# A change to a kernel

A Trainium2 kernel in Tile for eight cores. Each change is traced through the code before it is run; then its result is given, and at the end why.

## The inputs

From the reference program:

~~~python
kernel_name = 'mk_flamingo_gated_d1_seqx_r4_896e5e'
~~~

The reference program's inputs, by name, type and shape, before any split over the cores:

~~~text
x: bfloat16 [32, 256, 256]
ctx_1024: bfloat16 [32, 256, 256]
g_xattn: bfloat16 [1]
g_ffn: bfloat16 [1]
L0_xattn_Wq: bfloat16 [256, 256]
L0_xattn_bq: bfloat16 [256]
L0_xattn_Wk: bfloat16 [256, 256]
L0_xattn_bk: bfloat16 [256]
L0_xattn_Wv: bfloat16 [256, 256]
L0_xattn_bv: bfloat16 [256]
L0_xattn_Wo: bfloat16 [256, 256]
L0_xattn_bo: bfloat16 [256]
L0_ffn_w_gate: bfloat16 [768, 256]
L0_ffn_w_up: bfloat16 [768, 256]
L0_ffn_w_down: bfloat16 [256, 768]
~~~

## The kernel

This version passes the check below. Lines that stand in the diff are not repeated here, as marked.

~~~python
import numpy as np
import ml_dtypes
import concourse.bass as bass
from concourse import mybir
from concourse.kernels.custom_comms.operand import get_peer_info
from concourse.libnrt import PhysicalAddress, logical_to_physical_core_id
F32 = mybir.dt.float32
BF = mybir.dt.bfloat16
I16 = mybir.dt.int16
U16 = mybir.dt.uint16
I8 = mybir.dt.int8
ALU = mybir.AluOpType
ACTF = mybir.ActivationFunctionType
AX = mybir.AxisListType
G8 = [list(range(8))]
W = 178
QMAX = 32767.0
def input_shard_spec():
    c = ("core_a", "core_b", "hbm")
    return {"x": (c, None, None), "ctx_1024": (c, None, None), "L0_ffn_w_gate": (c, None), "L0_ffn_w_up": (c, None), "L0_ffn_w_down": (None, c)}
def _consts():
    bf = ml_dtypes.bfloat16
    p = np.arange(128)
    ident = np.eye(128)
    perm = np.zeros((128, 128))
    perm[p, p ^ 8] = 1.0
    inv = 1.0 / 10000.0 ** (np.arange(0, 16, 2) / 16.0)
    f = np.arange(256)[:, None] * inv[None, :]
    emb = np.concatenate([f, f], -1)
    cos, sin = np.cos(emb).T, np.sin(emb).T
    sin = sin * np.where(np.arange(16) < 8, -1.0, 1.0)[:, None]
    cos, sin = np.tile(cos, (8, 1)), np.tile(sin, (8, 1))
    j = np.arange(W)
    m0 = (np.abs(p[:, None] - j[None]) <= 50)
    m1 = (np.abs(p[:, None] + 50 - j[None]) <= 50)
    mneg = np.where(np.concatenate([m0, m1], 1), 0.0, -240000.0)
# ... lines 37 to 43 stand in the diff
def kernel(tc, ins, outs):
    nc = tc.nc
    V, S, P, T = nc.vector, nc.scalar, nc.gpsimd, nc.tensor
    out = outs[0]
    pid = nc.sync.partition_id()
    big_np, f32_np = _consts()
    cb_d = nc.inline_tensor(big_np, name="cbig")
    cf_d = nc.inline_tensor(f32_np, name="cf32")
    NB = big_np.shape[1]
    with tc.sbuf_pool(name="c", bufs=1) as cp, tc.sbuf_pool(name="w", bufs=3) as wp, tc.psum_pool(name="ps", bufs=1) as pp:
        n = [0]
        def bigps(dt=F32, cols=1024):
            n[0] += 1
            return pp.tile([128, cols], dt, name=f"b{n[0]}", tag="big", bufs=3)
        def sps(shape, dt=F32):
            n[0] += 1
            return pp.tile(shape, dt, name=f"s{n[0]}", tag="g", bufs=2)
        table = [None, None]
        def act(o, i, f, **kw):
            r = S.activation(o, i, f, **kw)
            tc.add_manual_dep(r.ins, table[0].ins.name, mybir.DependencyInfo(mybir.DependencyClass.NoSync, mybir.DependencyReason.DATA), reason="act table")
            table[1] = r
            return r
        def load_table(name):
            r = S.preload_act_table_set(name)
            if table[1] is not None:
                tc.add_manual_dep(r.ins, table[1].ins.name, mybir.DependencyInfo(mybir.DependencyClass.NoSync, mybir.DependencyReason.DATA), reason="act table")
            table[0] = r
        g2 = cp.tile([128, 2], BF, name="g2")
        xt = cp.tile([128, 8, 256], BF, name="xt")
        ct = cp.tile([128, 8, 256], BF, name="ct", tag="L2")
        wn = cp.tile([128, 4, 2, 256], BF, name="wn")
        cb = cp.tile([128, NB], BF, name="cb")
        cf = cp.tile([128, 130], F32, name="cf")
        b6 = cp.tile([6, 128], BF, name="b6")
        bo = cp.tile([128, 256], BF, name="bo")
        wff = cp.tile([128, 704], BF, name="wff")
        def lw(i, k):
            nc.scalar.dma_start(out=wn[:, i], in_=ins["L0_xattn_" + k].rearrange("(c p) f -> p c f", p=128))
        def lx(dst, k, h):
            nc.sync.dma_start(out=dst[:, 4 * h : 4 * h + 4], in_=ins[k][2 * h : 2 * h + 2].rearrange("b (h p) f -> p (b h) f", p=128))
        lx(xt, "x", 0)
        lw(0, "Wk")
        nc.sync.dma_start(out=cb[:, 0:256], in_=cb_d[:, 0:256])
        lw(1, "Wq")
        lx(ct, "ctx_1024", 0)
        for i, k in enumerate(("bk", "bq", "bv")):
            nc.gpsimd.dma_start(out=b6[2 * i : 2 * i + 2, :], in_=ins["L0_xattn_" + k].rearrange("(c p) -> c p", p=128))
        nc.sync.dma_start(out=cb[:, 256:], in_=cb_d[:, 256:])
        lw(2, "Wv")
        nc.sync.dma_start(out=cf[:], in_=cf_d[:, :])
        lx(xt, "x", 1)
        lx(ct, "ctx_1024", 1)
        lw(3, "Wo")
        load_table("natural_log_exp_and_others")
        vp = cp.tile([128, 8, 8, 2, 32], BF, name="vp", tag="L1")
        V.memset(vp[:], 0.0)
        V.memset(wff[96:128, 0:512], 0.0)
        for i, k in enumerate(("g_xattn", "g_ffn")):
            nc.gpsimd.dma_start(out=g2[:, i : i + 1], in_=ins[k][:].partition_broadcast(128))
        nc.gpsimd.dma_start(out=bo[:], in_=ins["L0_xattn_bo"][:].partition_broadcast(128))
        for i, k in enumerate(("w_gate", "w_up")):
            nc.gpsimd.dma_start(out=wff[0:96, i * 256 : i * 256 + 256], in_=ins["L0_ffn_" + k][:, :])
        nc.gpsimd.dma_start(out=wff[:, 512:704].rearrange("p (c f) -> p c f", f=96), in_=ins["L0_ffn_w_down"].rearrange("(c p) f -> p c f", p=128))
        ident, perm = cb[:, 0:128], cb[:, 128:256]
        tab = cb[:, 256:768].rearrange("p (v f) -> p v f", v=2)
        mneg = cb[:, 768 : 768 + 2 * W]
        ones2 = cb[:, 768 + 2 * W : 768 + 2 * W + 64].rearrange("p (a b) -> p a b", a=2)
        mask = cb[:, 832 + 2 * W : 832 + 4 * W]
        identf, me = cf[:, 0:128], cf[:, 128:130]
        onesf = cp.tile([1, 128], F32, name="onesf")
        V.memset(onesf[:], 1.0)
        wT = cp.tile([128, 4, 2, 2, 256], BF, name="wT")
        def wtrans(i, eng):
            nv = 2 if i < 2 else 1
            ps = sps([128, nv * 512], BF)
            for v in range(nv):
                for kc in range(2):
                    for oc in range(2):
                        o = v * 512 + kc * 256 + oc * 128
                        T.transpose(ps[:, o : o + 128], wn[:, i, oc, kc * 128 : kc * 128 + 128], perm if v else ident)
            eng(wT[:, i, 0:nv].rearrange("p v k f -> p (v k f)"), ps[:])
        cT = cp.tile([128, 2, 1024], BF, name="cT", tag="L4")
        xT = cp.tile([128, 2, 1024], BF, name="xT")
        def trans_half(src, dst, h, eng):
            ps = sps([128, 2, 512], BF)
            for kc in range(2):
# ... lines 131 to 137 stand in the diff
            rs = cp.tile([128, nt], F32, name=f"rs{n[0]}")
            for t in range(nt):
# ... lines 140 to 147 stand in the diff
        wtrans(0, S.copy)
        trans_half(ct, cT, 0, S.copy)
        layernorm(xt, xn, 0, 4)
        wtrans(1, V.tensor_copy)
        bps = sps([128, 6], BF)
        T.transpose(bps[:], b6[:], ident[0:6, 0:6])
        bcol = cp.tile([128, 6], BF, name="bcol")
        V.tensor_copy(bcol[:], bps[:])
        bps2 = sps([128, 8])
        T.matmul(bps2[:, 0:4], lhsT=ident, rhs=bcol[:, 0:4], start=True, stop=True)
        T.matmul(bps2[:, 4:8], lhsT=perm, rhs=bcol[:, 0:4], start=True, stop=True)
        bias = cp.tile([128, 2, 4], F32, name="bias")
# ... lines 160 to 166 stand in the diff
            hs = slice(h * 512, h * 512 + 512)
            ps = bigps()
# ... lines 169 to 180 stand in the diff
            d = dst[:, blk, hs]
            last_add[0] = V.tensor_add(d.rearrange("p (a b) -> p a b", a=2), t[:, 0], t[:, 1])
            if i == 0:
                for par in range(2):
                    (P if h else V).tensor_scalar(out=kE[:, par, blk, hs], in0=d, scalar1=me[:, par : par + 1], scalar2=1.0, op0=ALU.mult, op1=ALU.mult)
        def vproj(t0):
            ps = sps([128, 2, 256])
            for t in range(2):
                for kc in range(2):
                    T.matmul(ps[:, t], lhsT=cT[:, kc, (t0 + t) * 128 : (t0 + t) * 128 + 128], rhs=wT[:, 2, 0, kc], start=kc == 0, stop=kc == 1)
            p5 = ps[:].rearrange("p t (a b d) -> p t a b d", b=2, d=16)
            for par in range(2):
# ... lines 193 to 198 stand in the diff
                on_pe = par == 0 or b >= 2
                for rg in range(4 if on_pe else 0):
                    o = (rg % 2) * 512
                    T.matmul(tiles[rg // 2][:, o : o + 2 * W], lhsT=ident, rhs=mneg, start=True, stop=False, skip_group_check=True)
                for kt in range(2):
                    for rg in range(4):
                        o = (rg % 2) * 512 + kt * W
                        T.matmul(
                            tiles[rg // 2][:, o : o + W],
                            lhsT=kE[32 * rg : 32 * rg + 32, par, blk, b * 256 + kt * 128 : b * 256 + kt * 128 + 128],
                            rhs=qT[32 * rg : 32 * rg + 32, blk, b * 256 + kt * 78 : b * 256 + kt * 78 + W],
# ... lines 210 to 219 stand in the diff
            for par in range(2):
                for kt in range(2):
                    for vd in range(2):
                        for rg in range(4):
                            T.matmul(
                                pv[32 * rg : 32 * rg + 32, vd * 256 + kt * 78 : vd * 256 + kt * 78 + W],
                                lhsT=ones2[:, par] if vd else vp[:, b * 2 + kt, blk * 4 + rg, par],
                                rhs=pex[b, blk, par, rg // 2][:, rg % 2, kt * W : kt * W + W],
                                start=(par == 0 and kt == 0 and vd == 0),
                                stop=(par == 1 and kt == 1 and vd == 1),
# ... lines 230 to 239 stand in the diff
        x1 = cp.tile([128, 8, 256], F32, name="x1")
# ... lines 241 to 247 stand in the diff
                for blk in range(2):
# ... lines 249 to 255 stand in the diff
            ps = sps([128, 2, 256], BF)
            for kc in range(2):
                for u in range(2):
                    T.transpose(ps[:, kc, u * 128 : u * 128 + 128], xn2[:, t + u, kc * 128 : kc * 128 + 128], ident)
            S.copy(xnT[:, :, b * 256 : b * 256 + 256], ps[:])
        qk(0, 0, 0, True)
        qk(0, 0, 1, True)
        trans_half(xn, xT, 0, V.tensor_copy)
        qk(1, 0, 0, True)
        wtrans(2, S.copy)
        qk(1, 0, 1, True)
        scores(0, 0)
        vproj(0)
        layernorm(xt, xn, 4, 4)
        trans_half(ct, cT, 1, V.tensor_copy)
        scores(0, 1)
        vproj(2)
        e2 = cp.tile([128, 2], F32, name="e2")
        V.tensor_scalar(out=e2[:], in0=g2[:], scalar1=2.0, scalar2=60.0, op0=ALU.mult, op1=ALU.min)
        act(e2[:], e2[:], ACTF.Exp)
        V.tensor_scalar_add(e2[:], e2[:], 1.0)
        V.reciprocal(e2[:], e2[:])
        V.tensor_scalar(out=th[:], in0=e2[:], scalar1=-2.0, scalar2=1.0, op0=ALU.mult, op1=ALU.add)
        pvs(0, 0)
        trans_half(xn, xT, 1, V.tensor_copy)
        qk(0, 1, 0, True)
        scores(1, 0)
        pvs(0, 1)
        wtrans(3, V.tensor_copy)
        ps = sps([128, 256])
        for kc in range(2):
            T.matmul(ps[:], lhsT=bcol[:, 4 + kc : 5 + kc].to_broadcast([128, 128]), rhs=wT[:, 3, 0, kc], start=kc == 0, stop=kc == 1)
        V.tensor_tensor(out=tbo[:], in0=ps[:], in1=bo[:], op=ALU.add)
        V.tensor_scalar(out=tbo[:], in0=tbo[:], scalar1=th[:, 0:1], scalar2=None, op0=ALU.mult)
        P.tensor_tensor(out=xb[:], in0=xt[:], in1=tbo[:].unsqueeze(1).to_broadcast([128, 8, 256]), op=ALU.add)
        qk(1, 1, 0, True)
        scores(1, 1)
        pvs(1, 0)
        qk(0, 1, 1, True)
        oproj(0)
        vproj(4)
        scores(2, 0)
        pvs(1, 1)
        qk(1, 1, 1, True)
        xtrans(0)
        oproj(1)
        sblk = cp.tile([128, 22], F32, name="sblk")
        sinv = cp.tile([128, 22], F32, name="sinv")
        wq8 = cp.tile([128, 22, 32], I8, name="wq8")
        wdq = cp.tile([128, 704], BF, name="wdq")
        w3 = wff[:].rearrange("p (b k) -> p b k", k=32)
        first = V.tensor_reduce(out=sblk[:], in_=w3, axis=AX.X, op=ALU.max, apply_absolute_value=True)
        V.tensor_scalar(out=sblk[:], in0=sblk[:], scalar1=1.0 / 7.0, scalar2=1e-12, op0=ALU.mult, op1=ALU.max)
        V.reciprocal(sinv[:], sblk[:])
        V.tensor_tensor(out=wq8[:], in0=w3, in1=sinv[:].unsqueeze(2).to_broadcast([128, 22, 32]), op=ALU.mult)
        V.tensor_tensor(out=wdq[:].rearrange("p (b k) -> p b k", k=32), in0=wq8[:], in1=sblk[:].unsqueeze(2).to_broadcast([128, 22, 32]), op=ALU.mult)
        tc.add_manual_dep(first.ins, last_add[0].ins.name, mybir.DependencyInfo(mybir.DependencyClass.NoSync, mybir.DependencyReason.DATA), reason="order")
        vproj(6)
        scores(2, 1)
        pvs(2, 0)
        xtrans(1)
        scores(3, 0)
        pvs(2, 1)
        sgu_w = cp.tile([128, 4, 96], BF, name="sgu_w")
        sd_w = cp.tile([16, 1536], BF, name="sd_w")
        wgu = cp.tile([128, 4, 8, 96], BF, name="wgu")
        wdT = cp.tile([128, 6, 256], BF, name="wdT")
        ps = sps([128, 4, 96], BF)
        for i in range(4):
            T.transpose(ps[:, i], wdq[0:96, i * 128 : i * 128 + 128], ident[0:96, 0:96])
        V.tensor_copy(sgu_w[:], ps[:])
        for hf in range(2):
            ps = sps([16, 768], BF)
            for c in range(3):
                for oc in range(2):
                    o = 512 + oc * 96
                    T.transpose(ps[:, c * 256 + oc * 128 : c * 256 + oc * 128 + 128], wdq[:, o : o + 96].rearrange("p (j c) -> p c j", c=6)[:, 3 * hf + c], ident)
            V.tensor_copy(sd_w[:, hf * 768 : hf * 768 + 768], ps[:])
        wd2 = wdT[:].rearrange("p c f -> p (c f)")
        with tc.collective(replica_groups=G8, shared_outs=[wgu[:], wd2], sems=2) as cc:
            r1, r2 = cc.sems
            i1 = cc.remote_dma_broadcast_einops(wgu[:], sgu_w[:], remote_sem=r1, repeat="R p a f -> S p a R f")
            i2 = cc.remote_dma_broadcast_einops(wd2, sd_w[:], remote_sem=r2, repeat="R j f -> S (R j) f")
            cc.wait_inc(r1, i1, acquire=[wgu[:]])
            cc.wait_inc(r2, i2, acquire=[wd2])
        oproj(2)
        scores(3, 1)
        pvs(3, 0)
        pvs(3, 1)
        oproj(3)
        xtrans(2)
        load_table("exp_and_others")
        xtrans(3)
        def after(x, y):
            tc.add_manual_dep(x.ins, y.ins.name, mybir.DependencyInfo(mybir.DependencyClass.NoSync, mybir.DependencyReason.DATA), reason="order")
        def gsend(loc, k):
            nm = f"gm{n[0]}"
            n[0] += 1
            ev = cp.tile([128, 8, k], F32, name=nm + "e")
            lm = cp.tile([128, k], F32, name=nm + "l")
            with tc.collective(replica_groups=G8, shared_outs=[ev[:]], sems=1) as cc:
                (recv,) = cc.sems
                inc = cc.remote_dma_broadcast_einops(ev[:], loc[:], remote_sem=recv, repeat="R p f -> S p R f")
                cc.wait_inc(recv, inc, acquire=[ev[:]])
# ... lines 360 to 365 stand in the diff
            for i in range(k):
                T.transpose(ps[:, i], lm[:, i : i + 1], identf)
            V.tensor_reduce(out=row[:], in_=ps[:], axis=AX.X, op=ALU.max)
# ... lines 369 to 403 stand in the diff
                for h in range(2):
                    T.matmul(ps[:, h * 512 : h * 512 + 512], lhsT=wgu[:, i * 2 + kc].rearrange("p r f -> p (r f)").rearrange("p (m c) -> p c m", c=6)[:, c], rhs=xq[:, kc, h * 512 : h * 512 + 512], start=kc == 0, stop=kc == 1)
            S.copy(gb[:, i, c], ps[:])
# ... lines 407 to 479 stand in the diff
        g_u = gsend(redmax(stm[1][:], "l4"), 1)
        for c in range(3, 6):
# ... lines 482 to 505 stand in the diff
                act(uq[:, c], gb[:, 1, c], ACTF.Identity, scale=cu[:])
            else:
                P.tensor_scalar(out=uq[:, c], in0=gb[:, 1, c], scalar1=cu[:], scalar2=1.0, op0=ALU.mult, op1=ALU.mult)
        def product(c):
            V.tensor_tensor(out=pb[:, c], in0=hq[:, c], in1=uq[:, c], op=ALU.mult)
# ... lines 511 to 523 stand in the diff
        for c in range(3):
            uquant(c)
        for c in range(3):
            hquant(c + 3)
            product(c)
            uquant(c + 3)
        for c in range(3, 6):
# ... lines 531 to 537 stand in the diff
        V.tensor_tensor(out=co[:], in0=fp[:], in1=iso[:], op=ALU.mult)
        V.tensor_tensor(out=to[:], in0=so[:], in1=th[:, 1:2], op=ALU.mult)
        oi = hb[:].bitcast(I16)
        oq = cp.tile([128, 6, 1024], BF, name="oq", tag="L1")
        res = cp.tile([128, 8, 256], BF, name="res", tag="L3")
        every = cp.tile([128, 4, 8, 2, 256], BF, name="every", tag="L5")
        for t in range(4):
            hs = slice(t * 256, t * 256 + 256)
            for c in (0, 3):
                V.tensor_scalar(out=oi[:, c : c + 3, hs], in0=pb[:, c : c + 3, hs], scalar1=co[:], scalar2=None, op0=ALU.mult)
            S.copy(oq[:, 0:3, hs], oi[:, 0:3, hs])
            V.tensor_copy(oq[:, 3:6, hs], oi[:, 3:6, hs])
            for u in range(2):
                ps = sps([128, 256])
                for i, c in enumerate((3, 4, 5, 0, 1, 2)):
                    T.matmul(ps[:], lhsT=oq[:, c, (2 * t + u) * 128 : (2 * t + u) * 128 + 128], rhs=wdT[:, c], start=i == 0, stop=i == 5)
                V.scalar_tensor_tensor(out=res[:, 2 * t + u], in0=ps[:], scalar=to[:], in1=x1[:, 2 * t + u], op0=ALU.mult, op1=ALU.add)
        with tc.collective(replica_groups=G8, shared_outs=[every[:]], sems=4) as cc:
            for arm in tc.SwitchCoreId([mybir.EngineType.Pool], n=256):
                rank = arm.logical % 8
                phys = [PhysicalAddress.from_phys(logical_to_physical_core_id(arm.logical - rank + r, arm.node_id_4), node_id=arm.node_id_4) for r in range(8)]
                if rank:
                    info = get_peer_info(phys[rank], phys[0])
                    for t in range(4):
                        cc.remote_dma(every[:, t, rank], res[:, 2 * t : 2 * t + 2], remote_sem=cc.sems[t], pid=info.peer_pid, routing_id=info.peer_routing_id, dma_engine_mask=info.peer_dma_mask)
                else:
                    cc.wait_entry_barrier(synchronizes=[every[:]])
                    total = sum(get_peer_info(phys[r], phys[0]).peer_dma_mask.bit_count() for r in range(1, 8))
                    for t in range(4):
                        cc.wait_inc(cc.sems[t], total, acquire=[every[:, t]])
        with tc.If(pid == 0):
            for t in range(4):
                nc.sync.dma_start(out=out[t].rearrange("(h p) f -> p h f", p=128), in_=res[:, 2 * t : 2 * t + 2])
                for h in range(2):
                    nc.sync.dma_start(out=out[:, :, :].rearrange("(r t) (h p) f -> t h p r f", t=4, p=128)[t, h, :, 1:8], in_=every[:, t, 1:8, h])
~~~

## The check

Each version is built for the chip and then run in the instruction-level simulator with its race detector on. The run must end, and the outputs must be finite and agree with the reference within bounds. A version can fail by a data race, a semaphore race, a deadlock, NaN or inf, wrong values, a read of memory that it has not written, or a refusal by the build. The simulator fills memory that was never written with NaN and refuses most reads of bytes that still belong to an earlier tile. Tile gives a tile its slot at its first write; tiles of one tag take their slots in the order in which the code first writes them, while other ready work may be reordered; a deadlock over slots is found when the kernel is built. The race detector takes semaphore waits and drains, with what follows from them, as order. Queue order serves between TensorE's matmuls and transposes, except in the row-tile case below; on another engine it does not order a compute instruction's write after an earlier compute instruction's read, whatever the distance. It also counts as data races, when nothing orders them, two engines on one PSUM bank and 32-partition quadrant, reads included; two matmuls from different row tiles of one tiling mode into one bank and quadrant; and two Pool instructions in which different Q7 cores both read or both write the same 16 partitions, the cores being counted from each operand's start partition. A wait on an engine's compute instruction covers its earlier compute instructions. Most reads of SBUF or PSUM bytes last written under another tensor's name are refused, padding included.

## Change 1, to the kernel above

~~~diff
--- before.py
+++ after.py
@@ -37,7 +37,7 @@
     ones = np.zeros((128, 2, 32))
     ones[:, 0, :16] = 1
     ones[:, 1, 16:] = 1
-    big = np.concatenate([ident, perm, cos, sin, mneg, ones.reshape(128, 64), m0, m1], 1).astype(bf)
+    big = np.concatenate([ident, perm, cos, sin, mneg, ones.reshape(128, 64), m0 * 3.3e38, m1 * 3.3e38], 1).astype(bf)
     me = ((p // 16) % 2 == 0)
     f32 = np.concatenate([ident, np.stack([me, ~me], 1)], 1).astype(np.float32)
     return np.ascontiguousarray(big), np.ascontiguousarray(f32)
@@ -131,7 +131,9 @@
                 for t in range(4):
                     T.transpose(ps[:, kc, t * 128 : t * 128 + 128], src[:, 4 * h + t, kc * 128 : kc * 128 + 128], ident)
             eng(dst[:, :, h * 512 : h * 512 + 512], ps[:])
-        def layernorm(src, dst, t0, nt):
+        half = cp.tile([128, 2], F32, name="half")
+        V.memset(half[:], -0.5)
+        def layernorm(src, dst, t0, nt, slow=False):
             n[0] += 1
             st = cp.tile([128, nt, 6], F32, name=f"st{n[0]}")
             mv = cp.tile([128, nt, 2], F32, name=f"mv{n[0]}")
@@ -140,8 +142,11 @@
                 V.bn_stats(st[:, t], src[:, t0 + t])
                 V.bn_aggr(mv[:, t], st[:, t])
             V.tensor_scalar_add(rs[:], mv[:, :, 1], 1e-5)
-            act(rs[:], rs[:], ACTF.Ln)
-            act(rs[:], rs[:], ACTF.Exp, scale=-0.5)
+            if slow:
+                P.tensor_tensor(out=rs[:], in0=rs[:], in1=half[:, 0:nt], op=ALU.pow)
+            else:
+                act(rs[:], rs[:], ACTF.Ln)
+                act(rs[:], rs[:], ACTF.Exp, scale=-0.5)
             for t in range(nt):
                 V.tensor_scalar(out=dst[:, t0 + t], in0=src[:, t0 + t], scalar1=mv[:, t, 0:1], scalar2=rs[:, t : t + 1], op0=ALU.subtract, op1=ALU.mult)
         xn = cp.tile([128, 8, 256], BF, name="xn", tag="L3")
@@ -160,7 +165,7 @@
         V.tensor_copy(bias[:].rearrange("p a b -> p (a b)"), bps2[:])
         kqT = cp.tile([128, 2, 2, 1024], BF, name="kqT", tag="L7")
         kT, qT = kqT[:, 0], kqT[:, 1]
-        kE = cp.tile([128, 2, 2, 1024], BF, name="kE", tag="L6")
+        kE = cp.tile([128, 2, 2, 1024], BF, name="kE")
         last_add = [None]
         def qk(i, h, blk, on_act):
             src, dst = ((cT, kT), (xT, qT))[i]
@@ -169,12 +174,13 @@
             for v in range(2):
                 for kc in range(2):
                     T.matmul(ps[:, v * 512 : v * 512 + 512], lhsT=wT[:, i, v, kc, blk * 128 : blk * 128 + 128], rhs=src[:, kc, hs], start=kc == 0, stop=kc == 1)
-            t = wp.tile([128, 2, 2, 256], BF, name="t", bufs=3)
+            n[0] += 1
+            tk = wp.tile([128, 2, 2, 2, 256], BF, name=f"tk{n[0]}", tag="A", bufs=3)
+            t, kb = tk[:, 0], tk[:, 1]
             if on_act:
-                kb = wp.tile([128, 2, 2, 256], BF, name="kb", bufs=3)
                 for v in range(2):
                     act(kb[:, v], ps[:, v * 512 : v * 512 + 512].rearrange("p (a b) -> p a b", a=2), ACTF.Identity, bias=bias[:, v, i * 2 + blk : i * 2 + blk + 1])
-                V.tensor_tensor(out=t[:], in0=kb[:], in1=tab.unsqueeze(2).to_broadcast([128, 2, 2, 256]), op=ALU.mult)
+                V.tensor_tensor(out=t, in0=kb, in1=tab.unsqueeze(2).to_broadcast([128, 2, 2, 256]), op=ALU.mult)
             else:
                 for v in range(2):
                     V.scalar_tensor_tensor(out=t[:, v], in0=ps[:, v * 512 : v * 512 + 512].rearrange("p (a b) -> p a b", a=2), scalar=bias[:, v, i * 2 + blk : i * 2 + blk + 1], in1=tab[:, v].unsqueeze(1).to_broadcast([128, 2, 256]), op0=ALU.add, op1=ALU.mult)
@@ -193,6 +199,7 @@
                 V.tensor_copy(vp[:, t0 : t0 + 2, :, par, par * 16 : par * 16 + 16], p5[:, :, :, par])
         oT = cp.tile([128, 2, 1024], BF, name="oT")
         pex = {}
+        gd = cp.tile([128, 8], F32, name="gd")
         def scores(b, blk):
             for par in range(2):
                 tiles = [bigps(), bigps()]
@@ -210,10 +217,11 @@
                             start=not on_pe, stop=kt == 1 or not on_pe, skip_group_check=True,
                         )
                 for rp in range(2):
-                    e = wp.tile([128, 2, 2 * W], BF, name="e", bufs=10)
-                    act(e[:], tiles[rp][:].rearrange("p (a b) -> p a b", a=2)[:, :, 0 : 2 * W], ACTF.Exp, scale=0.25)
+                    n[0] += 1
+                    e = wp.tile([128, 1024], BF, name=f"e{n[0]}", tag="E", bufs=10)[:, 0 : 4 * W].rearrange("p (a b) -> p a b", a=2)
+                    act(e, tiles[rp][:].rearrange("p (a b) -> p a b", a=2)[:, :, 0 : 2 * W], ACTF.Exp, scale=0.25)
                     if not on_pe:
-                        V.tensor_tensor(out=e[:], in0=e[:], in1=mask.unsqueeze(1).to_broadcast([128, 2, 2 * W]), op=ALU.mult)
+                        V.tensor_tensor(out=e, in0=e, in1=mask.unsqueeze(1).to_broadcast([128, 2, 2 * W]), op=ALU.min)
                     pex[b, blk, par, rp] = e
         def pvs(b, blk):
             pv = sps([128, 512])
@@ -230,10 +238,12 @@
                                 skip_group_check=True,
                                 tile_position=(0, 32 * rg),
                             )
-            ln = wp.tile([128, 256], F32, name="ln")
+            ln = wp.tile([128, 256], F32, name="ln", bufs=2)
+            ri = wp.tile([128, 256], F32, name="ri", bufs=2)
             act(ln[:], pv[:, 256:512], ACTF.Ln)
-            act(ln[:], ln[:], ACTF.Exp, scale=-1.0)
-            V.tensor_tensor(out=oT[:, blk, b * 256 : b * 256 + 256], in0=pv[:, 0:256], in1=ln[:], op=ALU.mult)
+            act(ri[:], ln[:], ACTF.Exp, scale=-1.0)
+            V.tensor_tensor(out=oT[:, blk, b * 256 : b * 256 + 256], in0=pv[:, 0:256], in1=ri[:], op=ALU.mult)
+            V.tensor_reduce(out=gd[:, 2 * b + blk : 2 * b + blk + 1], in_=ln[:], axis=AX.X, op=ALU.max, apply_absolute_value=True)
         xb = cp.tile([128, 8, 256], F32, name="xb")
         tbo = cp.tile([128, 256], F32, name="tbo")
         th = cp.tile([128, 2], F32, name="th")
@@ -241,7 +251,7 @@
         xn2 = cp.tile([128, 8, 256], BF, name="xn2")
         xnT = cp.tile([128, 2, 1024], BF, name="xnT")
         st1 = cp.tile([128, 4], F32, name="st1")
-        def oproj(b):
+        def oproj(b, slow=False):
             t = 2 * b
             ps = sps([128, 2, 256])
             for u in range(2):
@@ -249,7 +259,46 @@
                     T.matmul(ps[:, u], lhsT=oT[:, blk, (t + u) * 128 : (t + u) * 128 + 128], rhs=wT[:, 3, 0, blk], start=blk == 0, stop=blk == 1)
             for u in range(2):
                 V.scalar_tensor_tensor(out=x1[:, t + u], in0=ps[:, u], scalar=th[:, 0:1], in1=xb[:, t + u], op0=ALU.mult, op1=ALU.add)
-            layernorm(x1, xn2, t, 2)
+            layernorm(x1, xn2, t, 2, slow)
+        def slow_attention(b):
+            for blk in range(2):
+                for qt in range(2):
+                    pv = sps([128, 128])
+                    for rg in range(4):
+                        for par in range(2):
+                            r = slice(32 * rg, 32 * rg + 32)
+                            ps = sps([128, W])
+                            k0 = b * 256 + 78 * qt
+                            q0 = b * 256 + 128 * qt
+                            T.matmul(ps[:], lhsT=qT[r, blk, q0 : q0 + 128], rhs=kE[r, par, blk, k0 : k0 + W], start=True, stop=True)
+                            n[0] += 1
+                            sf = wp.tile([128, 1024], F32, name=f"a{n[0]}", tag="A", bufs=3)
+                            ew = wp.tile([128, 1024], BF, name=f"e{n[0]}", tag="E", bufs=10)
+                            s = sf[:, 0:W]
+                            mx, sm = sf[:, 200:201], sf[:, 201:202]
+                            V.scalar_tensor_tensor(out=s, in0=mneg[:, qt * W : qt * W + W], scalar=1e25, in1=ps[:], op0=ALU.mult, op1=ALU.add)
+                            V.tensor_reduce(out=mx, in_=s, axis=AX.X, op=ALU.max)
+                            V.tensor_scalar(out=s, in0=s, scalar1=mx, scalar2=None, op0=ALU.subtract)
+                            S.activation(s, s, ACTF.Exp, scale=0.25)
+                            V.tensor_reduce(out=sm, in_=s, axis=AX.X, op=ALU.add)
+                            V.reciprocal(sm, sm)
+                            V.memset(ew[:, 0:256], 0.0)
+                            V.tensor_scalar(out=ew[:, 78 * qt : 78 * qt + W], in0=s, scalar1=sm, scalar2=None, op0=ALU.mult)
+                            pt = bigps(BF, 2048)
+                            for kt in range(2):
+                                T.transpose(pt[:, kt * 128 : kt * 128 + 128], ew[:, kt * 128 : kt * 128 + 128], ident)
+                            V.tensor_copy(ew[:, 256:512], pt[:, 0:256])
+                            for kt in range(2):
+                                T.matmul(
+                                    pv[r, :],
+                                    lhsT=vp[:, b * 2 + kt, blk * 4 + rg, par],
+                                    rhs=ew[:, 256 + kt * 128 : 384 + kt * 128],
+                                    start=(par == 0 and kt == 0),
+                                    stop=(par == 1 and kt == 1),
+                                    skip_group_check=True,
+                                    tile_position=(0, 32 * rg),
+                                )
+                    V.tensor_copy(oT[:, blk, b * 256 + qt * 128 : b * 256 + qt * 128 + 128], pv[:])
         def xtrans(b):
             t = 2 * b
             V.tensor_reduce(out=st1[:, b : b + 1], in_=xn2[:, t : t + 2].rearrange("p a b -> p (a b)"), axis=AX.X, op=ALU.max, apply_absolute_value=True)
@@ -360,6 +409,7 @@
             return nm, ev, lm, k
         def gfinish(g):
             nm, ev, lm, k = g
+            n[0] += 1
             V.tensor_reduce(out=lm[:], in_=ev[:].rearrange("p r k -> p k r"), axis=AX.X, op=ALU.max)
             row = cp.tile([1, k], F32, name=nm + "r")
             ps = sps([1, k, 128])
@@ -369,35 +419,53 @@
             ps2 = sps([128, k])
             T.matmul(ps2[:], lhsT=onesf[:], rhs=row[:], start=True, stop=True)
             return ps2
-        def gmax(loc, k):
-            return gfinish(gsend(loc, k))
-        sc = lambda nm: cp.tile([128, 1], F32, name=nm)
+        tiny = {}
+        def sc(nm, dt=F32, k=1):
+            if nm not in tiny:
+                tiny[nm] = cp.tile([128, k], dt, name=nm)
+            return tiny[nm]
         def ts(o, i, s1, s2, op0, op1):
-            V.tensor_scalar(out=o[:], in0=i, scalar1=s1, scalar2=s2, op0=op0, op1=op1)
-        def absmax(src, acc, nm="ab"):
-            ab = wp.tile([128, 1024], BF, name=nm, bufs=2 if nm == "ab" else 1)
+            return V.tensor_scalar(out=o[:], in0=i, scalar1=s1, scalar2=s2, op0=op0, op1=op1)
+        def scratch(dt=BF):
+            n[0] += 1
+            return wp.tile([128, 1024], dt, name=f"e{n[0]}", tag="E", bufs=10)
+        def rowmax(src, acc, op=ALU.max):
+            ab = scratch()
+            return V.tensor_scalar(out=ab[:], in0=src, scalar1=1.0, scalar2=None, op0=ALU.mult, op1=op, accum_out=acc)
+        def absmax(src, acc):
+            ab = scratch()
             first = V.tensor_scalar(out=ab[:].bitcast(U16), in0=src.bitcast(U16), scalar1=0x7FFF, scalar2=None, op0=ALU.bitwise_and)
             return first, V.tensor_scalar(out=ab[:], in0=ab[:], scalar1=1.0, scalar2=None, op0=ALU.mult, op1=ALU.max, accum_out=acc)
         def redmax(st, nm):
             l = sc(nm)
             V.tensor_reduce(out=l[:], in_=st, axis=AX.X, op=ALU.max)
             return l
-        gx = gfinish(gsend(redmax(st1[:], "l1"), 1))
-        sx, isx = sc("sx"), sc("isx")
-        ts(sx, gx[:], 1.0 / QMAX, 1e-12, ALU.mult, ALU.max)
-        V.reciprocal(isx[:], sx[:])
         xi = cp.tile([128, 2, 1024], I16, name="xi", tag="L2")
         xq = cp.tile([128, 2, 1024], BF, name="xq", tag="L4")
-        for h in range(2):
-            hs = slice(h * 512, h * 512 + 512)
-            r = V.tensor_scalar(out=xi[:, :, hs], in0=xnT[:, :, hs], scalar1=isx[:], scalar2=None, op0=ALU.mult)
-            if h:
-                after(r, prev)
-            prev = V.tensor_copy(xq[:, :, hs], xi[:, :, hs])
+        lx1 = sc("lx1", k=2)
+        gxs = sc("gxs", k=2)
+        def quant_x():
+            V.tensor_reduce(out=lx1[:, 0:1], in_=st1[:], axis=AX.X, op=ALU.max)
+            gx = gfinish(gsend(lx1, 2))
+            sx, isx = sc("sx"), sc("isx")
+            ts(sx, gx[:, 0:1], 1.0 / QMAX, 1e-12, ALU.mult, ALU.max)
+            V.reciprocal(isx[:], sx[:])
+            V.tensor_copy(gxs[:], gx[:])
+            prev = None
+            for h in range(2):
+                hs = slice(h * 512, h * 512 + 512)
+                r = V.tensor_scalar(out=xi[:, :, hs], in0=xnT[:, :, hs], scalar1=isx[:], scalar2=None, op0=ALU.mult)
+                if prev is not None:
+                    after(r, prev)
+                prev = V.tensor_copy(xq[:, :, hs], xi[:, :, hs])
         gb = cp.tile([128, 2, 6, 1024], BF, name="gb", tag="L5")
         gq = gb[:, 0].bitcast(I16)
         uq = gb[:, 1].bitcast(I16)
         stm = [cp.tile([128, 6], F32, name=f"stm{i}") for i in range(4)]
+        sqa = cp.tile([128, 4, 1024], U16, name="sqa", tag="L7")
+        hb = cp.tile([128, 6, 1024], BF, name="hb", tag="L6")
+        pb = hb
+        hq = hb[:].bitcast(I16)
         def project(i, c):
             ps = bigps()
             for kc in range(2):
@@ -407,73 +475,71 @@
         ucl = [None]
         def scales(g, nm):
             s, inv, c = sc(nm + "s"), sc(nm + "i"), sc(nm + "c")
-            ts(s, g[:], sx[:], 1.0 / QMAX, ALU.mult, ALU.mult)
+            ts(s, g[:], sc("sx")[:], 1.0 / QMAX, ALU.mult, ALU.mult)
             ts(s, s[:], 1e-12, None, ALU.max, ALU.bypass)
             V.reciprocal(inv[:], s[:])
-            ucl[0] = V.tensor_scalar(out=c[:], in0=inv[:], scalar1=sx[:], scalar2=None, op0=ALU.mult)
+            ucl[0] = ts(c, inv[:], sc("sx")[:], None, ALU.mult, ALU.bypass)
             return s, c
-        st2 = cp.tile([128, 2], F32, name="st2")
-        def signed(src, acc, op):
-            ab = wp.tile([128, 1024], BF, name="ab", bufs=2)
-            V.tensor_scalar(out=ab[:], in0=src, scalar1=1.0, scalar2=None, op0=ALU.mult, op1=op, accum_out=acc)
-        def ha_scale(g, c_src):
+        def ha_scale(g):
+            sh, ish, ch, fh = sc("sh"), sc("ish"), sc("ch"), sc("fh")
             ts(sh, g[:], fh[:], 1.0 / QMAX, ALU.mult, ALU.mult)
             ts(sh, sh[:], 1e-12, None, ALU.max, ALU.bypass)
             V.reciprocal(ish[:], sh[:])
             V.tensor_tensor(out=ch[:], in0=fh[:], in1=ish[:], op=ALU.mult)
-        for c in range(6):
-            project(0, c)
-            signed(gb[:, 0, c], stm[0][:, c : c + 1], ALU.max)
-            signed(gb[:, 0, c], stm[2][:, c : c + 1], ALU.min)
-        V.tensor_reduce(out=st2[:, 0:1], in_=stm[0][:], axis=AX.X, op=ALU.max)
-        V.tensor_reduce(out=st2[:, 1:2], in_=stm[2][:], axis=AX.X, op=ALU.min)
-        ts(st2[:, 1:2], st2[:, 1:2], -1.0, None, ALU.mult, ALU.bypass)
-        g_g = gsend(st2, 2)
+        def gate_phase():
+            for c in range(6):
+                project(0, c)
+                rowmax(gb[:, 0, c], stm[0][:, c : c + 1])
+                rowmax(gb[:, 0, c], stm[2][:, c : c + 1], ALU.min)
+            st2 = sc("st2", k=2)
+            V.tensor_reduce(out=st2[:, 0:1], in_=stm[0][:], axis=AX.X, op=ALU.max)
+            V.tensor_reduce(out=st2[:, 1:2], in_=stm[2][:], axis=AX.X, op=ALU.min)
+            V.tensor_scalar(out=st2[:, 1:2], in0=st2[:, 1:2], scalar1=-1.0, scalar2=None, op0=ALU.mult)
+            return gsend(st2, 2)
+        def gate_scales(g_g):
+            gg = gfinish(g_g)
+            gm2, gmx = sc("gm2", k=2), sc("gmx")
+            V.tensor_copy(gm2[:], gg[:])
+            V.tensor_tensor(out=gmx[:], in0=gm2[:, 0:1], in1=gm2[:, 1:2], op=ALU.max)
+            sg, cg = scales(gmx, "g")
+            ts(sc("hsg"), sg[:], 0.5, None, ALU.mult, ALU.bypass)
+            ts(sc("fh"), sg[:], 1.0 / 65536.0, None, ALU.mult, ALU.bypass)
+        def sigmoid_q(c, hold=None):
+            tt = wp.tile([128, 1024], F32, name=f"a{n[0]}", tag="A", bufs=3)
+            n[0] += 1
+            act(tt[:], gq[:, c], ACTF.Tanh, scale=sc("hsg")[:])
+            sq = scratch(U16)[:] if hold is None else hold
+            P.tensor_scalar(out=sq, in0=tt[:], scalar1=32768.0, scalar2=32768.0, op0=ALU.mult, op1=ALU.add)
+            return sq
+        def gquant(c):
+            return V.tensor_scalar(out=gq[:, c], in0=gb[:, 0, c], scalar1=sc("gc")[:], scalar2=None, op0=ALU.mult)
+        V.tensor_reduce(out=lx1[:, 1:2], in_=gd[:], axis=AX.X, op=ALU.max)
+        quant_x()
+        g_g = gate_phase()
         for c in range(6):
             project(1, c)
             if c < 3:
                 absmax(gb[:, 1, c], stm[1][:, c : c + 1])
-        gg = gfinish(g_g)
-        gm2, gmx = cp.tile([128, 2], F32, name="gm2"), sc("gmx")
-        V.tensor_copy(gm2[:], gg[:])
-        V.tensor_tensor(out=gmx[:], in0=gm2[:, 0:1], in1=gm2[:, 1:2], op=ALU.max)
-        sg, cg = scales(gmx, "g")
-        hsg, fh = sc("hsg"), sc("fh")
-        ts(hsg, sg[:], 0.5, None, ALU.mult, ALU.bypass)
-        ts(fh, sg[:], 1.0 / 65536.0, None, ALU.mult, ALU.bypass)
-        qp, tp, sp_, hp, df = cp.tile([128, 1], I16, name="qp"), sc("tp"), cp.tile([128, 1], U16, name="sp_"), sc("hp"), sc("df")
-        sqa = cp.tile([128, 4, 1024], U16, name="sqa", tag="L7")
-        def sigmoid_q(c, fallback=False):
-            tt = wp.tile([128, 1024], F32, name="ttf" if fallback else "tt", bufs=1 if fallback else 2)
-            act(tt[:], gq[:, c], ACTF.Tanh, scale=hsg[:])
-            if fallback:
-                sq = wp.tile([128, 1024], U16, name="sqf", bufs=1)[:]
-            elif c < 4:
-                sq = sqa[:, c]
-            else:
-                sq = wp.tile([128, 1024], U16, name="sq", bufs=2)[:]
-            P.tensor_scalar(out=sq, in0=tt[:], scalar1=32768.0, scalar2=32768.0, op0=ALU.mult, op1=ALU.add)
-            return sq
-        def gquant(c):
-            return V.tensor_scalar(out=gq[:, c], in0=gb[:, 0, c], scalar1=cg[:], scalar2=None, op0=ALU.mult)
+        gate_scales(g_g)
+        qp, tp, sp_, hp, df, dd = sc("qp", I16), sc("tp"), sc("sp_", U16), sc("hp"), sc("df"), sc("dd")
         gq0 = gquant(0)
-        ts(qp, gm2[:, 0:1], cg[:], None, ALU.mult, ALU.bypass)
-        act(tp[:], qp[:], ACTF.Tanh, scale=hsg[:])
-        pre = {0: sigmoid_q(0)}
+        ts(qp, sc("gm2", k=2)[:, 0:1], sc("gc")[:], None, ALU.mult, ALU.bypass)
+        act(tp[:], qp[:], ACTF.Tanh, scale=sc("hsg")[:])
+        pre = {0: sigmoid_q(0, sqa[:, 0])}
         gquant(1)
         ts(sp_, tp[:], 32768.0, 32768.0, ALU.mult, ALU.add)
         V.tensor_tensor(out=hp[:], in0=qp[:], in1=sp_[:], op=ALU.mult)
-        sh, ish, ch = sc("sh"), sc("ish"), sc("ch")
-        ts(df, sg[:], 0.25, 0.279, ALU.mult, ALU.add)
+        ts(df, sc("gs")[:], 0.25, 0.279, ALU.mult, ALU.add)
+        ts(dd, hp[:], sc("fh")[:], df[:], ALU.mult, ALU.subtract)
+        ts(dd, dd[:], 0.0, None, ALU.is_lt, ALU.bypass)
         flag = cp.tile([1, 1], mybir.dt.int32, name="flag")
-        dd = sc("dd")
-        ts(dd, hp[:], fh[:], df[:], ALU.mult, ALU.subtract)
-        V.tensor_scalar(out=flag[:], in0=dd[0:1, :], scalar1=0.0, scalar2=None, op0=ALU.is_lt)
-        ha_scale(hp, None)
-        hb = cp.tile([128, 6, 1024], BF, name="hb", tag="L6")
+        fs = sc("fs")
+        ts(fs, gxs[:, 1:2], 55.0, 2.0, ALU.is_gt, ALU.mult)
+        V.tensor_tensor(out=flag[:], in0=dd[0:1, :], in1=fs[0:1, :], op=ALU.add)
+        ha_scale(hp)
         gquant(2)
         for c in range(1, 3):
-            pre[c] = sigmoid_q(c)
+            pre[c] = sigmoid_q(c, sqa[:, c])
         for c in range(3, 6):
             first, last = absmax(gb[:, 1, c], stm[1][:, c : c + 1])
             after(first, gq0)
@@ -482,24 +548,34 @@
             after(gquant(c), last)
         for c in range(2):
             after(V.tensor_tensor(out=hb[:, c], in0=gq[:, c], in1=pre[c], op=ALU.mult), last)
-        pre[3] = sigmoid_q(3)
-        fv = nc.values_load(flag[0:1, 0:1], min_val=0, max_val=1)
+        pre[3] = sigmoid_q(3, sqa[:, 3])
+        fv = nc.values_load(flag[0:1, 0:1], min_val=0, max_val=3)
         with tc.If(fv > 0):
+            with tc.If(fv > 1):
+                for b in range(4):
+                    slow_attention(b)
+                    oproj(b, True)
+                    xtrans(b)
+                quant_x()
+                gate_scales(gate_phase())
+                for c in range(6):
+                    project(1, c)
+                    absmax(gb[:, 1, c], stm[1][:, c : c + 1])
+                    gquant(c)
+                g_u2 = gsend(redmax(stm[1][:], "l4"), 1)
+                V.tensor_copy(g_u[1][:], g_u2[1][:])
             for c in range(6):
-                sq = sigmoid_q(c, True)
+                sq = sigmoid_q(c, sqa[:, c] if c < 4 else None)
                 V.tensor_tensor(out=hb[:, c], in0=gq[:, c], in1=sq, op=ALU.mult)
-                absmax(hb[:, c], stm[2][:, c : c + 1], "abf")
-            ghf = gmax(redmax(stm[2][:], "l3"), 1)
-            ha_scale(ghf, None)
-        pb = hb
-        hq = hb[:].bitcast(I16)
+                absmax(hb[:, c], stm[2][:, c : c + 1])
+            ha_scale(gfinish(gsend(redmax(stm[2][:], "l3"), 1)))
         def hquant(c):
+            if c < 2:
+                V.tensor_scalar(out=hq[:, c], in0=hb[:, c], scalar1=sc("ch")[:], scalar2=None, op0=ALU.mult)
+                return
             sq = pre[c] if c in pre else sigmoid_q(c)
-            if c < 2:
-                V.tensor_scalar(out=hq[:, c], in0=hb[:, c], scalar1=ch[:], scalar2=None, op0=ALU.mult)
-                return
-            gc = wp.tile([128, 1024], BF, name="gc", bufs=2)
-            act(gc[:], gq[:, c], ACTF.Identity, scale=ch[:])
+            gc = scratch()
+            act(gc[:], gq[:, c], ACTF.Identity, scale=sc("ch")[:])
             after(V.tensor_tensor(out=hq[:, c], in0=gc[:], in1=sq, op=ALU.mult), ucl[0])
         def uquant(c):
             if c in (1, 4):
@@ -511,13 +587,12 @@
             if c in (0, 5):
                 absmax(pb[:, c], stm[3][:, c : c + 1])
             else:
-                ab = wp.tile([128, 1024], BF, name="ab", bufs=2)
+                ab = scratch()
                 act(ab[:], pb[:, c], ACTF.Abs)
-                V.tensor_scalar(out=ab[:], in0=ab[:], scalar1=1.0, scalar2=None, op0=ALU.mult, op1=ALU.max, accum_out=stm[3][:, c : c + 1])
+                rowmax(ab[:], stm[3][:, c : c + 1])
         for c in range(2):
             hquant(c)
-        gu = gfinish(g_u)
-        su, cu = scales(gu, "u")
+        su, cu = scales(gfinish(g_u), "u")
         for c in range(4, 6):
             pre[c] = sigmoid_q(c)
         hquant(2)
@@ -531,7 +606,7 @@
             product(c)
         gp = gfinish(gsend(redmax(stm[3][:], "l5"), 1))
         fp, so, iso, co, to = sc("fp"), sc("so"), sc("iso"), sc("co"), sc("to")
-        V.tensor_tensor(out=fp[:], in0=sh[:], in1=su[:], op=ALU.mult)
+        V.tensor_tensor(out=fp[:], in0=sc("sh")[:], in1=su[:], op=ALU.mult)
         ts(so, gp[:], fp[:], 1.0 / QMAX, ALU.mult, ALU.mult)
         ts(so, so[:], 1e-12, None, ALU.max, ALU.bypass)
         V.reciprocal(iso[:], so[:])
~~~

### Trace

1. Hunks in order.
- Constants: the last mask columns become `m0 * 3.3e38`.
- `half` [128,2] F32 is added, with a `slow` branch of `layernorm` using Pool `pow`.
- `kE` loses tag L6. `kqT` keeps tag L7.
- `qk`: `t` and `kb` become halves of `tk`, tag A, 3 bufs.
- `scores`: `e` becomes a view of a tag E tile, 10 bufs, and the mask uses `min`.
- `pvs`: `ri` is separate from `ln`, and a maximum goes to `gd`.
- `oproj` takes `slow`, and `slow_attention` is new: it reads `qT`, `kE`, `vp`, `mneg` and uses PSUM tags g and big.
- The quantization code becomes functions. `sc` caches tiles in `tiny`, and scratch moves to tag E.
- `sqa` (L7) and `hb` (L6) are declared earlier.
- The flag takes values 0 to 3, and a nested `tc.If(fv > 1)` reruns attention, x quantization and the projections.
- `hquant`, `product` and the tail use the new helpers.

2. Constants and `min`. 3.3e38 is under the bf16 maximum of about 3.39e38, and 0 stays 0. With `e` at least 0, `min(e, 0)` is 0 and `min(e, 3.3e38)` is `e`, so the result equals the old product for finite scores. The same `mask` slice is read. Closed.

3. Tags A and E. `tk` is 2·2·2·256·2 = 4096 bytes, and `sf` and `tt` (1024 F32) are also 4096. `e`, `ew` and scratch are 2048 each. Is unwritten padding read? `e` covers 0:712 and `act` writes all 712. With `on_act` false only `t` is written and read. In `ew`, the memset covers 0:256 and the weights land at 78·qt : 78·qt+178, ending at 178 or 256. Columns 256:512 are written by the copy before the matmul reads 256:384 and 384:512. In `sf`, columns 0:178, 200 and 201 are each written first. This closes.

4. `gd`. Indices 2b+blk run from 0 to 7 over the eight `pvs` calls, so all eight columns are written before `V.tensor_reduce(out=lx1[:, 1:2], in_=gd[:]`. `lx1` column 0 is written inside `quant_x`. `gsend(lx1, 2)` then has both columns, and `gx[:, 0:1]` fits ps2 [128,2].

5. PSUM in `slow_attention`. `pv` holds one of the two g slots, and `ps` rotates through the other: each `ps` is consumed by the `scalar_tensor_tensor` before the next. `bigps(BF, 2048)` is 4096 bytes, equal to F32 1024. Row groups rg = 0..3 write separate `ps` tiles in turn. The `pv[r, :]` outputs use column tile 32·rg with K=128, so each group stays in its own quadrant and `start` on par 0, kt 0 clears only that quadrant, as the Trainium skill (PSUM) describes the zero region. Sound.

6. Lifetimes of what `slow_attention` reads, each against its tag. `kE` has its own name now, so `hb` in L6 does not take its slot. `vp` is L1, shared with `oq`, whose first write comes after the If: this lasts. `mneg` and `ident` live in `cb`, without a shared tag. `qT` is the open one: `kT, qT = kqT[:, 0], kqT[:, 1]`, with `kqT = cp.tile([128, 2, 2, 1024], BF, name="kqT", tag="L7")`. Who else is in L7? `sqa = cp.tile([128, 4, 1024], U16, name="sqa", tag="L7")`. Both are 8192 bytes, and `cp` is `bufs=1`, so the tag has a single slot.

7. Does `sqa` get its first write before the slow read of `qT`? The main path has `pre = {0: sigmoid_q(0, sqa[:, 0])}`, then `sqa[:, 1]` and `sqa[:, 2]` in the loop, then `pre[3] = sigmoid_q(3, sqa[:, 3])`, all before `with tc.If(fv > 0)`. In `sigmoid_q`, `hold` is not None, so Pool writes straight into `sqa`. Only afterwards does `slow_attention(b)` issue `T.matmul(ps[:], lhsT=qT[r, blk, q0 : q0 + 128], ...)`, for b = 0 through 3.

8. Slot order by hand. `kqT` takes the L7 slot at the first `qk`. Its release depends on all its accessors, and the last is now the matmul of `slow_attention(3)`, blk 1, qt 1, inside the If. `sqa[:, 0]` is the first write of `sqa` and needs that slot, so it waits for the If body. Before the change the last reader of `kqT` was `scores(3, 1)`, long before `sqa`.

9. Could the If be scheduled ahead of the `sqa` writes, breaking the wait? The If is one unit and cannot be interleaved with outside work. Its body contains `sigmoid_q(c, sqa[:, c] if c < 4 else None)`, which writes `sqa` after the outer writes, and `V.tensor_tensor(out=hb[:, c], in0=gq[:, c], in1=sq, ...)`. The latter follows the outer `hb[:, c] = gq·pre[c]` for c = 0, 1, which reads `sqa[:, 0]` and `sqa[:, 1]`. So the If needs the outer `sqa` writes, and those writes need the slot that only the If's readers give up. The cycle is closed: `sqa[:, 0]` → release of `kqT` → If → `hb[:, 0]` → `sqa[:, 0]`. It does not depend on `fv`, since the accesses are traced whether or not the branch runs.

10. Would this instead be a read of another tile's bytes? That needs `sqa` to be given the slot while `kqT` still has a reader to come; the release covers all accessors, so the slot is withheld. The failure is a wait without end, seen while the kernel is built.

11. The rest, briefly. `ct`/`xi` (L2) and `cT`/`xq` (L4): the slow path reads neither `ct` nor `cT`, and rewriting `xi` and `xq` keeps their names. `xn`/`res` (L3): the slow path writes `xn2`, not `xn`. `gb`/`every` (L5): `every` is first written after the If. For Pool `pow` with SBUF operands the Trainium skill does not say whether it is legal. `kE` out of L6 adds 8 KiB at most; the total is not formed here.

12. Weighing. The L7 cycle is present on every schedule and arises at build, ahead of any run-time value. The `pow` operand is only an uncertainty. Forecast: the build finds a deadlock over the slot shared by `kqT` and `sqa`.

Verdict before the run: it deadlocks (chance of passing: 6 in 100).

### Result

The version deadlocked.

~~~text
concourse.bass_interp.DeadlockException: Deadlock detected!
Tile sqa_1150 (needed by I-1326, InstTensorScalarPtr from kernel.py::512) is waiting for a slot of tag 'L7' of pool 'c' (bufs=1); all of that tag's slots are held by kqT_203.
Tile a162_1373 (needed by I-1374, InstActivation from kernel.py::63) is waiting for a slot of tag 'A' of pool 'w' (bufs=3); all of that tag's slots are held by a155_1324, a156_1345, a157_1348.
If the tiles on a line above must be live at the same time, raise bufs= for their tag or give some of them another tag.
Core 0, ins I-1371, InstTensorTensor from kernel.py::550 deadlocked waiting for instruction I-1326, InstTensorScalarPtr from kernel.py::512 to complete in instruction I-1371
Core 0, ins I-1372, InstTensorTensor from kernel.py::550 deadlocked waiting for instruction I-1347, InstTensorScalarPtr from kernel.py::512 to complete in instruction I-1372
Core 0, ins I-1375, InstTensorScalarPtr from kernel.py::512 deadlocked waiting for instruction I-1374, InstActivation from kernel.py::63 to complete in instruction I-1375
Core 0, ins I-1390, BassTileConditionalBlock from kernel.py::553 deadlocked waiting for instruction I-1326, InstTensorScalarPtr from kernel.py::512 to complete in instruction I-1390
Core 0, ins I-1390, BassTileConditionalBlock from kernel.py::553 deadlocked waiting for instruction I-1371, InstTensorTensor from kernel.py::550 to complete in instruction I-1390
Core 0, ins I-1390, BassTileConditionalBlock from kernel.py::553 deadlocked waiting for instruction I-1372, InstTensorTensor from kernel.py::550 to complete in instruction I-1390
Core 0, ins I-1390, BassTileConditionalBlock from kernel.py::553 deadlocked waiting for instruction I-1347, InstTensorScalarPtr from kernel.py::512 to complete in instruction I-1390
Core 0, ins I-1390, BassTileConditionalBlock from kernel.py::553 deadlocked waiting for instruction I-1374, InstActivation from kernel.py::63 to complete in instruction I-1390
C
~~~

## Trying a fix

Steps 7 to 9 hold: `sqa_1150`, needed by I-1326, waits for L7, held by `kqT_203` until block I-1390. The tag A line (I-1374, `a162_1373`) follows from it, since `sigmoid_q` stalls. Repair: `sqa` needs its own slot, as both tiles must live together.

~~~diff
--- before.py
+++ after.py
@@ -463,5 +463,5 @@
         uq = gb[:, 1].bitcast(I16)
         stm = [cp.tile([128, 6], F32, name=f"stm{i}") for i in range(4)]
-        sqa = cp.tile([128, 4, 1024], U16, name="sqa", tag="L7")
+        sqa = cp.tile([128, 4, 1024], U16, name="sqa")
         hb = cp.tile([128, 6, 1024], BF, name="hb", tag="L6")
         pb = hb
~~~

`sqa[:, 0]` no longer waits for `kqT`, so Pool drains the three tag A tiles and the If can follow. The cost is 8192 bytes per partition. The change had shrunk pool `w` by about 21 KB on the printed tiles, more than `kE` and `sqa` add together, so space likely suffices. The nested If, its collectives and Pool `pow` have not run yet and remain the main risk. Chance of passing: 69 in 100.

The patched version passed the check.

The patched version passed; it was not run on a chip. The patch cures the fault for the check: `sqa` no longer needs the bytes of `kqT`, so the cycle is gone. It adds no order and keeps the whole change; what it gives up is the sharing of 8192 bytes per partition. The pass also shows that the space suffices. It does not show that the nested branch was taken.

## Why change 1 failed

The rule that decides the case is Tile's: a tile's release depends on all its accessors, those traced in a conditional block included, and the next tile of a `bufs=1` tag can be first written only after that release. The message confirms the holder, and it shows the other half of the cycle: the conditional block I-1390 waits for I-1326, the first write of `sqa`. Before the change these lines were safe because the printed reader of `qT`, `scores`, had no call after `scores(3, 1)`, ahead of every write of `sqa`.

On a chip. The build stops while the instructions are being ordered, so no program exists and nothing reaches a chip.

The trace in hindsight. The forecast was right. Steps 6 to 9 decided it, and they hold.

Step 2, outside the cycle, is false where it says that `min` equals the old product for finite scores. A large finite score makes `Exp` overflow to inf, where the old product gives inf (mask 1) or NaN (mask 0) and `min` gives about 3.3e38 or 0. This had no part in the deadlock. The trace did not foresee the tag "A" line, a consequence of the same stall: three `a…` tiles are held and a fourth waits.

The patched version settles two doubts of step 11: the build accepts Pool `pow` (it stands in the conditional branch, and the printed text does not show whether the simulator ran it), and the space still fits with `kE` and `sqa` both outside shared tags. The values that `slow_attention` gives when the branch is taken remain unshown.

To carry over. When a change adds a read of an old tile inside a conditional block, check whether a later tile that must take its slot is first written before that block, and whether the block depends on that write, directly or through other instructions.
